# A change to a kernel

A Trainium2 kernel in raw Bass. Each change is traced through the code before it is run; then its result is given, and at the end why.

## The inputs

From the reference program:

~~~python
kernel_name = 'mk_gnn_ffn_d1_gnn_r8_4c6cfe'
~~~

The reference program's inputs, by name, type and shape:

~~~text
x: float32 [384, 1024]
src: int32 [6144]
dst: int32 [6144]
edge_type_5: int32 [6144]
L0_gnn_edge_type_weights: float32 [4]
L0_gnn_wq: float32 [1024, 1024]
L0_gnn_bq: float32 [1024]
L0_gnn_wk: float32 [1024, 1024]
L0_gnn_bk: float32 [1024]
L0_gnn_wv: float32 [1024, 1024]
L0_gnn_bv: float32 [1024]
L0_gnn_wiq: float32 [1024, 1024]
L0_gnn_biq: float32 [1024]
L0_gnn_wik: float32 [1024, 1024]
L0_gnn_bik: float32 [1024]
L0_gnn_wiv: float32 [1024, 1024]
L0_gnn_biv: float32 [1024]
L0_gnn_wo: float32 [1024, 1024]
L0_gnn_bo: float32 [1024]
L0_ffn_clip_x: float32 [1]
L0_ffn_clip_down: float32 [1]
L0_ffn_w_gate: float32 [352, 1024]
L0_ffn_w_up: float32 [352, 1024]
L0_ffn_w_down: float32 [1024, 352]
~~~

## The kernel

This version passes the check below. Parts that the changes do not touch are left out, as marked.

~~~python
from contextlib import ExitStack
import concourse.bass as bass
from concourse import mybir
P = 128
ALU = mybir.AluOpType
ACT = mybir.ActivationFunctionType
AX = mybir.AxisListType
F32 = mybir.dt.float32
F32R = mybir.dt.float32r
BF16 = mybir.dt.bfloat16
F16 = mybir.dt.float16
I32 = mybir.dt.int32
RING = 4
AHEAD = 2
LAYERS = 4
ROUND = 1.5 * 2.0 ** 23
QMAX = 127.0
NO_EDGE = -1.0e30
EPS = 1e-5
HEADS = 16
FEATURE_MAJOR = 5
FFN_JOBS = [("gate_up", 0), ("gate_up", 1), ("gate_up", 2), ("down", 0), ("down", 1)]
def gnn_ffn(nc, x, weights, bias_cols, bo, edge_cols, edge_rows, type_weights, clips, w_gate_up, w_down, layers, out):
    N, F = x.shape
    NT = N // P
    KT = F // P
    HALF = F // 2
    D = F // HEADS
    EC = edge_cols.shape[2]
    SPAN = P // 2
    IT = w_gate_up.shape[0] // 2
    I = w_down.shape[2]
    SCALE = float(D) ** -0.5
    UNITS = weights.shape[0]
    GROUPS = KT // RING
    assert NT == 3 and KT == 8 and D == 64 and UNITS == 7 * KT and IT * P <= N
    assert EC % (2 * LAYERS) == 0 and EC <= 64 and 4 * (EC + 1) < 2 ** 20
    with ExitStack() as ctx:
        def sb(name, shape, dt, stack=ctx):
            return stack.enter_context(nc.sbuf_tensor(name, shape, dt))
        def sem(name):
            return ctx.enter_context(nc.semaphore(name))
        bank = [ctx.enter_context(nc.psum_tensor(f"bank{b}", [P, 512], F32)) for b in range(8)]
        rows = sb("rows", [P, NT, F], F32)
# ... lines 45 to 50 left out
            classes = sb("classes", [P, NT, N], F32, early)
        downT = sb("downT", [P, IT, F], BF16)
        ident = sb("ident", [P, P], F32)
        ident_b = sb("ident_b", [P, P], BF16)
        ones = sb("ones", [P, P], F32)
        bias = sb("bias", [P, 6, KT], F32)
        bo_all = sb("bo_all", [P, F], F32)
        stats = sb("stats", [P, NT, 2, 6], F32)
        mean_var = sb("mean_var", [P, NT, 2], F32)
        newton = sb("newton", [P, 6, NT], F32)
        neg_max = sb("neg_max", [P, 2, NT], F32)
        row_sum = sb("row_sum", [P, 2, NT], F32)
        row_inv = sb("row_inv", [P, 2, NT], F32)
        type_w = sb("type_w", [P, 5, 4], F32)
        clip = sb("clip", [P, 4, 2], F32)
        gate_up_scale = sb("gate_up_scale", [P, IT, 2], F32)
        down_scale = sb("down_scale", [P, KT], F32)
        q_inv = sb("q_inv", [P, 4], F32)
        extremes = sb("extremes", [P, NT, 2, 2], F32)
        top = sb("top", [P, 24], F32)
        act_scale = sb("act_scale", [P, 2, IT], F32)
        cell_value = sb("cell_value", [P, 2, EC], I32)
        staged = [sb(f"staged{b}", [P, 2, LAYERS], I32) for b in range(2)]
        with ExitStack() as early:
            key_parts = sb("key_parts", [P, 2, 192], I32, early)
            keys = sb("keys", [P, 192], F32, early)
            same = sb("same", [P, SPAN // KT, P - 1], BF16, early)
            overridden = sb("overridden", [P, SPAN], BF16, early)
            edge_i = sb("edge_i", [P, 3, EC], I32, early)
            edge_f = sb("edge_f", [P, 3, EC], F32, early)
            edge_value = sb("edge_value", [P, 3, EC], F32, early)
            edge_cell = sb("edge_cell", [P, EC], F32, early)
            alive = sb("alive", [P, EC], F32, early)
            spare_cell = sb("spare_cell", [P, 1], F32, early)
        with ExitStack() as late:
# ... lines 86 to 88 left out
            hidden = sb("hidden", [P, IT, N], F32, late)
            hqT = sb("hqT", [P, IT, N], BF16, late)
            diagonals = sb("diagonals", [P, F], F32, late)
            spread = sb("spread", [P, F], F32, late)
        k2_hi = sb("k2_hi", [P, KT, N], F32R)
        k2_lo = sb("k2_lo", [P, KT, N], F32R)
        q2_hi = sb("q2_hi", [P, KT, N], F32R)
        q2_lo = sb("q2_lo", [P, KT, N], F32R)
        with ExitStack() as late:
            normed2 = sb("normed2", [P, NT, F], F32, late)
            ffn_out = sb("ffn_out", [P, NT, F], F32, late)
        xT_hi = sb("xT_hi", [P, KT, N], F32R)
        xT_lo = sb("xT_lo", [P, KT, N], F32R)
        v2_hi = xT_hi[:].rearrange("p a b -> p (a b)").rearrange("p (m f) -> p m f", m=NT)
# ... lines 103 to 105 left out
        yT_hi = sb("yT_hi", [P, KT, N], F32R)
        yT_lo = sb("yT_lo", [P, KT, N], F32R)
# ... lines 108 to 117 left out
        bo_landed = sem("bo_landed")
# ... lines 119 to 143 left out
        norm_ready = sem("norm_ready")
        norm_last_ready = sem("norm_last_ready")
# ... lines 146 to 149 left out
        lo_split = sem("lo_split")
        unit_done = sem("unit_done")
        y_hi_ready = sem("y_hi_ready")
        y_ready = sem("y_ready")
        ffn_scaled = sem("ffn_scaled")
        ffn_rounded = sem("ffn_rounded")
        ffn_turned = sem("ffn_turned")
        ffn_ready = sem("ffn_ready")
        v2_done = sem("v2_done")
        v2_hi_ready = sem("v2_hi_ready")
        v2_ready = sem("v2_ready")
        scores_done = sem("scores_done")
        scored = sem("scored")
        exp_ready = sem("exp_ready")
        inv_ready = sem("inv_ready")
        probs_ready = sem("probs_ready")
        probs_turned = sem("probs_turned")
        pT_hi_ready = sem("pT_hi_ready")
# ... lines 168 to 171 left out
        residual_ready = sem("residual_ready")
# ... lines 173 to 189 left out
        spread_done = sem("spread_done")
        spread_ready = sem("spread_ready")
        ffn_out_ready = sem("ffn_out_ready")
        out_first = sem("out_first")
        out_second = sem("out_second")
        stored = sem("stored")
        WO_TAILS = (3, 7)
        layer_rows = (mask, classes, picked[0], picked[1])
        GATE_UP_BANKS = ((0, 1, 2), (3, 4, 5))
        TURN_ORDER = (0, 1, 3, 4, 2, 5)
        ACT_PIECES = (0, 2, 3, 5)
        ACT_LAST = (4, 5)
        DVE_ORDER = (1, 0, 2, 4, 3, 5)
        V2_BANKS = ((0, 1, 2), (5, 6, 3))
        def piece(n):
            c, m = n // NT, n % NT
            return slice(0, P), slice(4 * c, 4 * c + 4), slice(m * P, (m + 1) * P)
        def unit(p, g, r):
            return g * RING + (p * KT + r)
        block = ctx.enter_context(nc.Block())
        @block.sync
        def _(sp):
            for m in range(NT):
                sp.dma_start(rows[:, m, :], x.rearrange("(m p) f -> p m f", p=P)[:, m, :]).then_inc(x_landed[m], 16)
            for r in range(RING):
                sp.dma_start(raw[r][:], weights[r]).then_inc(w_landed[r], 16)
# ... lines 216 to 220 left out
            for g in range(2):
                sp.dma_start(ffn_raw[:, g * F:(g + 1) * F], w_gate_up[g]).then_inc(ffn_first_landed, 16)
            sp.dma_start(bo_all[:], bo.partition_broadcast(P)).then_inc(bo_landed, 16)
            with sp.Fori(1, UNITS // RING) as g:
                for r in range(RING):
                    sp.wait_ge(hi_split, g * RING + (r + 1 - RING))
                    sp.wait_ge(lo_split, g * RING + (r + 1 - RING))
                    sp.dma_start(raw[r][:], weights[bass.ds(g * RING + r, 1)].rearrange("a p f -> (a p) f")) \
                        .then_inc(w_landed[r], 16)
# ... lines 230 to 236 left out
        def _(pool):
            steps = [0]
            def step(ins):
                ins.then_inc(pool_step, 1)
                steps[0] += 1
                pool.wait_ge(pool_step, steps[0])
# ... lines 243 to 263 left out
            def load_ffn(j):
                kind, t = FFN_JOBS[j]
                pool.wait_ge(ffn_rounded, j)
                if kind == "gate_up":
                    for g in range(2):
                        pool.dma_start(ffn_raw[:, g * F:(g + 1) * F], w_gate_up[2 * t + g]).then_inc(ffn_landed, 16)
                else:
                    for g in range(2):
                        pool.dma_start(ffn_raw[:, 2 * g * I:(2 * g + 2) * I].rearrange("p (t i) -> p t i", t=2),
                                       w_down[4 * t + 2 * g:4 * t + 2 * g + 2].rearrange("t p i -> p t i")) \
                            .then_inc(ffn_landed, 16)
            def ffn_integers(j):
                width, tiles = (F, 2) if FFN_JOBS[j][0] == "gate_up" else (I, 4)
                pool.wait_ge(ffn_scaled, j + 1)
                for g in range(tiles):
                    s = slice(g * width, (g + 1) * width)
                    step(pool.tensor_scalar(ffn_raw[:, s], ffn_raw[:, s], q_inv[:, g:g + 1], ROUND, ALU.mult, ALU.add))
                if j:
                    pool.wait_ge(ffn_turned, j)
                s = slice(0, tiles * width)
                pool.tensor_scalar(ffn_int[:, s], ffn_raw[:, s], -ROUND, 1.0, ALU.add, ALU.mult) \
                    .then_inc(ffn_rounded, 1)
            def tail(p, g, r):
                n = (r + AHEAD) % RING
                pool.wait_ge(hi_split, unit(p, g, r) + (AHEAD + 1))
                pool.tensor_tensor(w_lo[n][:], raw[n][:], w_hi[n][:].bitcast(F32), ALU.subtract).then_inc(lo_split, 1)
            with pool.Fori(0, GROUPS) as g:
                for r in range(RING):
                    tail(0, g, r)
            ffn_integers(0)
            load_ffn(1)
            pool.wait_ge(cells_ready, 1)
            pool.wait_ge(layers_cleared, 16 * LAYERS)
            pool.sem_inc(edges_staged, 1)
            def write_chunks(i, first):
                for b in range(2):
                    pool.tensor_copy(staged[b][:], cell_value[:, :, bass.ds(i * (2 * LAYERS) + b * LAYERS, LAYERS)]) \
                        .then_inc(edges_staged, 1)
                    pool.wait_ge(edges_staged, i * 2 + b + 2)
                    for g in range(LAYERS):
                        if b or not first:
                            pool.wait_ge(written[g], (i * 2 + b) * 16)
                        pool.sem_inc(chunk_turn, 1)
                        pool.indirect_dma_start(layers[g], bass.IndirectOffsetOnAxis(ap=staged[b][:, 0, g:g + 1], axis=0),
                                                staged[b][:, 1, g:g + 1], None).then_inc(written[g], 16)
            write_chunks(0, True)
            with pool.Fori(1, EC // (2 * LAYERS)) as i:
                write_chunks(i, False)
            for g in range(LAYERS):
                pool.wait_ge(written[g], 16 * (EC // LAYERS))
                pool.dma_start(layer_rows[g][:].bitcast(I32),
                               layers[g][0:N * N, :].rearrange("(m p n) o -> p m (n o)", p=P, n=N)) \
                    .then_inc(layers_landed, 16)
            pool.wait_ge(norm_ready, NT - 1)
            pool.wait_ge(norm_last_ready, 1)
            pool.wait_ge(bo_landed, 16)
            for m in range(NT):
                pool.tensor_tensor(rows[:, m, :], rows[:, m, :], bo_all[:], ALU.add).then_inc(residual_ready, 1)
            def add_picked(j):
                pool.wait_ge(picked_ready, j + 1)
                if j:
                    pool.wait_ge(picked_used, j)
                pool.tensor_tensor(mask[:], mask[:], picked[j % 2][:], ALU.add).then_inc(picked_used, 1)
            for j in range(1, 3):
                ffn_integers(j)
                load_ffn(j + 1)
            for j in range(4):
                add_picked(j)
            pool.wait_ge(picked_used, 4)
            pool.sem_inc(mask_ready, 1)
            ffn_integers(3)
            load_ffn(4)
            ffn_integers(4)
            for h in range(HEADS):
                for m in range(NT):
                    pool.wait_ge(inv_ready, NT * h + m + 1)
                    pool.tensor_scalar(probs[h % 2][:, m, :], probs[h % 2][:, m, :], row_inv[:, h % 2, m:m + 1], 1.0,
                                       ALU.mult, ALU.mult).then_inc(probs_ready, 1)
                if h in WO_TAILS:
                    u = WO_TAILS.index(h)
                    pool.wait_ge(lo_split, unit(6, 0, AHEAD + u))
                    tail(6, 0, u)
            pool.wait_ge(scored, NT * HEADS)
            for t in range(KT):
                pool.tensor_scalar(diagonals[:, t * P:(t + 1) * P], ident[:], down_scale[:, t:t + 1], 1.0,
                                   ALU.mult, ALU.mult).then_inc(diagonals_ready, 1)
            for n in DVE_ORDER:
                if n in ACT_LAST:
                    continue
                at = piece(n)
                pool.wait_ge(x_clipped, DVE_ORDER.index(n) + 1)
                pool.tensor_scalar(xqT[at], turned[at], -ROUND, 1.0, ALU.add, ALU.mult).then_inc(xq_ready, 1)
            for m in range(NT):
                pool.wait_ge(ffn_out_ready, m + 1)
# ... lines 358 to 360 left out
        def _(pe):
            def three(out_ap, a_hi, a_lo, b_hi, b_lo, first, last):
                pe.matmul(out_ap, a_hi, b_hi, start=first, stop=False)
                pe.matmul(out_ap, a_hi, b_lo, start=False, stop=False)
                return pe.matmul(out_ap, a_lo, b_hi, start=False, stop=last)
# ... lines 366 to 378 left out
            def project(p):
                src_hi, src_lo = (xT_hi, xT_lo) if p % 2 == 0 else (yT_hi, yT_lo)
                with pe.Fori(0, GROUPS) as g:
                    for r in range(RING):
                        u = unit(p, g, r)
                        pe.wait_ge(lo_split, u + 1)
                        pe.wait_ge(y_ready, u + 1)
                        for k in range(KT):
                            if p == 0 and r == 0 and k % 4 == 0:
                                pe.wait_ge(xT_ready, 2 * NT if k else 2 * NT - 1)
                            if p % 2 and r == 0 and k > KT - RING:
                                pe.wait_ge(y_ready, (p - 1) * KT + k + 1 + RING)
                            s = slice(k * P, (k + 1) * P)
                            mm = three(bank[r][:, 0:N], w_hi[r][:, s], w_lo[r][:, s], src_hi[:, k, :], src_lo[:, k, :],
                                       k == 0, k == KT - 1)
                        mm.then_inc(unit_done, 1)
# ... lines 395 to 409 left out
                        for q in range(4):
                            c = (4 * (it % 2) + q) * P
                            mm = pe.transpose(into[0:w, c:c + P], ffn_int[:, q * I + it * P:q * I + it * P + w],
                                              ident_b[:])
                mm.then_inc(ffn_turned, 1)
            def scores(h):
                a, c = slice(h % 2 * D, (h % 2 + 1) * D), h // 2
                for m in range(NT):
                    if h:
                        pe.wait_ge(scored, NT * (h - 1) + m + 1)
                    else:
                        pe.wait_ge(v2_ready, m + 1)
                    n = slice(m * P, (m + 1) * P)
                    three(bank[m][:, 0:N], q2_hi[a, c, n], q2_lo[a, c, n], k2_hi[a, c, :], k2_lo[a, c, :],
                          True, True).then_inc(scores_done, 1)
            project(0)
            pe.wait_ge(compared, 2 * KT + 1)
            pe.matmul(bank[4][0:SPAN, 0:EC], overridden[0:EC, :], ident_b[0:EC, 0:EC], start=True, stop=True)
            pe.matmul(bank[4][64:64 + SPAN, 0:EC], overridden[64:64 + EC, :], ident_b[64:64 + EC, 64:64 + EC],
                      start=True, stop=True).then_inc(dead_ready, 1)
            project(1)
            turn_ffn(0)
# ... lines 432 to 436 left out
            for h in range(2):
                for r in range(RING):
                    pe.wait_ge(lo_split, unit(5, h, r) + 1)
                    for b in range(2):
                        k = 2 * r + b
                        if h == 0:
                            pe.wait_ge(y_ready, 4 * KT + k + 1 + RING)
                        s = slice(b * HALF, (b + 1) * HALF)
                        for m in range(NT):
                            if h == 0 and k == 0:
                                pe.wait_ge(y_ready, 4 * KT + RING + m + 1 + RING)
                            n = slice(m * P, (m + 1) * P)
                            mm = three(bank[V2_BANKS[h][m]][:], yT_hi[:, k, n], yT_lo[:, k, n],
# ... lines 450 to 456 left out
            def turn_probs(h):
                if h:
                    pe.wait_ge(pT_ready, NT * h)
                else:
                    pe.wait_ge(v2_ready, 2 * NT)
                    pe.wait_ge(ffn_ready, 10)
                for m in range(NT):
                    pe.wait_ge(probs_ready, NT * h + m + 1)
                    for c in range(NT):
                        mm = pe.transpose(bank[3 + c][:, m * P:(m + 1) * P], probs[h % 2][:, m, c * P:(c + 1) * P],
                                          ident[:])
                mm.then_inc(probs_turned, 1)
            def values(h):
                first = h // 2 * 2 * D
                width = D * (1 + h % 2)
                if h >= 2:
                    pe.wait_ge(o_ready, h - 1)
                for c in range(NT):
                    pe.wait_ge(pT_ready, NT * h + c + 1)
                    mm = three(bank[6 + h % 2][0:width, 0:N], v2_hi[:, c, first:first + width],
                               v2_lo[:, c, first:first + width], pT_hi[:, c, :], pT_lo[:, c, :], c == 0, c == NT - 1)
                mm.then_inc(values_done, 1)
# ... lines 479 to 520 left out
            def keep_warm(count):
                for _ in range(count):
                    pe.matmul(bank[7][:, 0:IT * P], gate_upT[:, 0, 0, 0:P], gate_upT[:, 0, 0, :], start=True, stop=True)
            def top_as_row(n):
                pe.wait_ge(top_ready, n + 1)
                pe.transpose(bank[7][0:1, 0:P], top[:, n:n + 1], ident[:]).then_inc(top_row, 1)
            def spread_top(n):
                pe.wait_ge(top_one, n + 1)
                pe.matmul(bank[6][:, n:n + 1], ones[0:1, :], top[0:1, 2 + n:3 + n], start=True, stop=True) \
                    .then_inc(top_all, 1)
# ... lines 531 to 543 left out
            def gate_up(g, t, blocks):
                for k in blocks:
                    mm = pe.matmul(bank[GATE_UP_BANKS[g][t]][:, 0:N], gate_upT[:, k, g, t * P:(t + 1) * P],
                                   xqT[:, k, :], start=(k == 0), stop=(k == KT - 1))
                if k == KT - 1:
                    mm.then_inc(gate_up_done, 1)
# ... lines 550 to 572 left out
        def _(act):
            def head(p, g, r):
                n = (r + AHEAD) % RING
                groups = g + (p * GROUPS + (r + AHEAD) // RING)
                act.wait_ge(w_landed[n], groups * 16 + 16)
                act.wait_ge(unit_done, unit(p, g, r) + (AHEAD + 1))
                act.activation(w_hi[n][:], raw[n][:], ACT.Copy).then_inc(hi_split, 1)
            def head_of_first(u):
                act.wait_ge(w_landed[u], 16)
                act.activation(w_hi[u][:], raw[u][:], ACT.Copy).then_inc(hi_split, 1)
            def root(n, m):
                act.wait_ge(var_ready, NT * n + m + 1)
                act.activation(newton[:, 1, m:m + 1], newton[:, 2, m:m + 1], ACT.Sqrt).then_inc(root_ready, 1)
            def normalise(m):
                act.wait_ge(std_ready, m + 1)
                act.activation(normed[:, m, :], rows[:, m, :], ACT.Identity, bias=newton[:, 5, m:m + 1],
                               scale=newton[:, 0, m:m + 1]).then_inc(norm_ready, 1)
# ... lines 590 to 602 left out
            for g in range(LAYERS):
                act.dma_start(layers[g][0:N * N, :].rearrange("(m p n) o -> p m (n o)", p=P, n=N),
                              (picked[0] if g else mask)[:].bitcast(I32)).then_inc(layers_cleared, 16)
            act.wait_ge(consts_landed, 48)
            act.activation(clip[:, 1, :], clip[:, 0, :], ACT.Exp, scale=-1.0).then_inc(softplus_exp, 1)
            act.activation(type_w[:, 1, :], type_w[:, 0, :], ACT.Abs).then_inc(act_step, 1)
            act.wait_ge(act_step, 1)
            act.activation(type_w[:, 2, :], type_w[:, 1, :], ACT.Exp, scale=-1.0).then_inc(act_step, 1)
            act.wait_ge(act_step, 2)
            act.activation(type_w[:, 3, :], type_w[:, 2, :], ACT.Ln, bias=1.0).then_inc(softplus_exp, 1)
            def project(p):
                dst = (yT_hi, q2_hi, yT_hi, k2_hi, yT_hi)[p]
                with act.Fori(0, GROUPS) as g:
                    for r in range(RING):
                        head(p, g, r)
                        act.wait_ge(unit_done, unit(p, g, r) + (1 + RING))
                        act.activation(dst[:, bass.ds(g * RING + r, 1), :].rearrange("p a n -> p (a n)"),
                                       bank[r][:, 0:N], ACT.Identity,
                                       bias=bias[:, p, bass.ds(g * RING + r, 1)]).then_inc(y_hi_ready, 1)
            def take_ffn(j):
                kind, t = FFN_JOBS[j]
                act.wait_ge(ffn_turned, j + 1)
                into = bank[4][:].bitcast(BF16)
                if kind == "gate_up":
                    ins = act.activation(gate_upT[:, :, 0, t * P:(t + 1) * P], into.rearrange("p (k i) -> p k i", k=KT),
                                         ACT.Copy)
                else:
                    ins = act.activation(downT[:, 0:2, 4 * t * P:4 * (t + 1) * P],
                                         into.rearrange("p (t f) -> p t f", t=2), ACT.Copy)
                ins.then_inc(ffn_ready, 1)
            def exponentials(h, tiles):
                b = h % 2
                for m in tiles:
                    act.wait_ge(scored, NT * h + m + 1)
                    act.activation(probs[b][:, m, :], probs[b][:, m, :], ACT.Exp, bias=neg_max[:, b, m:m + 1],
                                   scale=-1.0, accum_out=row_sum[:, b, m:m + 1]).then_inc(exp_ready, 1)
            project(0)
            project(1)
            take_ffn(0)
            project(2)
            project(3)
            take_ffn(1)
            project(4)
            take_ffn(2)
            for h in range(2):
                for r in range(RING):
                    head(5, h, r)
                for m in range(NT):
                    if m < NT - 1:
                        act.wait_ge(v2_done, 2 * h + m + 1)
                    else:
                        act.wait_ge(unit_done, unit(5, h, RING - 1) + 1 + RING)
                    act.activation(v2_hi[:, m, h * HALF:(h + 1) * HALF], bank[V2_BANKS[h][m]][:], ACT.Copy) \
                        .then_inc(v2_hi_ready, 1)
                if h == 0:
                    act.wait_ge(mask_ready, 1)
                take_ffn(3 + h)
                if h == 0:
                    exponentials(0, range(NT))
            def probs_head(h):
                act.wait_ge(probs_turned, h + 1)
                for c in range(NT):
                    act.activation(pT_hi[:, c, :], bank[3 + c][:, 0:N], ACT.Copy).then_inc(pT_hi_ready, 1)
            def output_head(h):
                a = slice(h % 2 * D, (h % 2 + 1) * D)
                act.wait_ge(values_done, h + 1)
                act.activation(yT_hi[a, h // 2, :], bank[6 + h % 2][a, 0:N], ACT.Identity,
                               bias=bias[a, 5, h // 2:h // 2 + 1]).then_inc(o_hi_ready, 1)
            for i in range(1, HEADS + 2):
                if i < HEADS:
                    exponentials(i, range(NT - 1))
                if i <= HEADS:
                    probs_head(i - 1)
                if i in WO_TAILS:
                    head(6, 0, WO_TAILS.index(i))
                if i < HEADS:
                    exponentials(i, (NT - 1,))
                if i >= 2:
                    output_head(i - 2)
            for r in range(2, RING + AHEAD):
                head(6, r // RING, r % RING)
            act.wait_ge(spread_done, 1)
            for b in range(2):
                act.activation(spread[:, b * HALF:(b + 1) * HALF], bank[6 + b][:], ACT.Copy).then_inc(spread_ready, 1)
            for m in range(NT):
                root(1, m)
            act.activation(clip[:, 1, :], clip[:, 0, :], ACT.Sigmoid).then_inc(softplus_exp, 1)
            act.wait_ge(quant_ready, 1)
            for n in ACT_PIECES:
                act.wait_ge(norm2_turned, TURN_ORDER.index(n) + 1)
                act.activation(turned[piece(n)],
                               bank[n][:].rearrange("p (k n) -> p k n", k=4), ACT.Identity, bias=top[:, 8:9],
                               scale=top[:, 6:7]).then_inc(x_rounded, 1)
            for n in ACT_LAST:
                act.wait_ge(x_clipped, DVE_ORDER.index(n) + 1)
                act.activation(xqT[piece(n)], turned[piece(n)], ACT.Identity, bias=top[:, 9:10]).then_inc(xq_last_ready, 1)
            for t in range(IT):
                act.wait_ge(gate_up_done, t + 1)
# ... lines 701 to 703 left out
        def _(dve):
            steps = [0]
            def step(ins):
                ins.then_inc(dve_step, 1)
                steps[0] += 1
                dve.wait_ge(dve_step, steps[0])
            def f32(ap):
                return ap.bitcast(F32)
            def tail(p, g, r):
                n = (r + AHEAD) % RING
                dve.wait_ge(hi_split, unit(p, g, r) + (AHEAD + 1))
                dve.tensor_tensor(w_lo[n][:], raw[n][:], f32(w_hi[n][:]), ALU.subtract).then_inc(lo_split, 1)
            def variance(n, m):
                step(dve.bn_aggr(mean_var[:, m, :], stats[:, m, :, :]))
                dve.tensor_scalar(newton[:, 2, m:m + 1], mean_var[:, m, 1:2], EPS, None, ALU.add).then_inc(var_ready, 1)
            def inverse_std(n, m):
                y, root, v, t, u = (newton[:, i, m:m + 1] for i in range(5))
                dve.wait_ge(root_ready, NT * n + m + 1)
                step(dve.reciprocal(y, root))
                step(dve.scalar_tensor_tensor(out=t, in0=y, scalar=-0.5, in1=y, op0=ALU.mult, op1=ALU.mult))
                step(dve.tensor_tensor(u, t, v, ALU.mult))
                step(dve.scalar_tensor_tensor(out=y, in0=u, scalar=1.5, in1=y, op0=ALU.add, op1=ALU.mult))
            def normalise_last():
                m = NT - 1
                dve.tensor_scalar(normed[:, m, :], rows[:, m, :], mean_var[:, m, 0:1], newton[:, 0, m:m + 1],
                                  ALU.subtract, ALU.mult).then_inc(norm_last_ready, 1)
            def shift(m):
                dve.scalar_tensor_tensor(out=newton[:, 5, m:m + 1], in0=mean_var[:, m, 0:1], scalar=-1.0,
                                         in1=newton[:, 0, m:m + 1], op0=ALU.mult, op1=ALU.mult).then_inc(std_ready, 1)
# ... lines 733 to 744 left out
            for n in range(2 * NT):
# ... lines 746 to 748 left out
                dve.tensor_tensor(xT_lo[at], bank[2 + n][:].rearrange("p (k n) -> p k n", k=4), f32(xT_hi[at]),
                                  ALU.subtract).then_inc(xT_ready, 1)
            dve.wait_ge(edges_landed, 16 * 5)
            dve.wait_ge(edge_consts, 1)
# ... lines 753 to 763 left out
            def project(p, groups=None):
                if groups is None:
                    with dve.Fori(0, GROUPS) as g:
                        project_group(p, g)
                for g in groups or ():
                    project_group(p, g)
            def project_group(p, g):
                dst_lo = (yT_lo, q2_lo, yT_lo, k2_lo, yT_lo)[p]
                dst_hi = (yT_hi, q2_hi, yT_hi, k2_hi, yT_hi)[p]
                for r in range(RING):
                    if p == 0:
                        find_doubles(g, r)
                    else:
                        tail(p, g, r)
                    u = unit(p, g, r)
                    dve.wait_ge(y_hi_ready, u + 1)
                    c = bass.ds(g * RING + r, 1)
                    dve.scalar_tensor_tensor(out=dst_lo[:, c, :].rearrange("p a n -> p (a n)"), in0=bank[r][:, 0:N],
                                             scalar=bias[:, p, c], in1=f32(dst_hi[:, c, :].rearrange("p a n -> p (a n)")),
                                             op0=ALU.add, op1=ALU.subtract).then_inc(y_ready, 1)
            def find_doubles(g, r):
                w = SPAN // KT
                at = g * (RING * w) + r * w
                n = g * (2 * RING) + 2 * r
                own = keys[:, bass.ds(at, w)].unsqueeze(2).to_broadcast([P, w, P - 1])
                later = bass.AP(keys, at + 1, [[keys.shape[1], P], [1, w], [1, P - 1]])
                dve.wait_ge(compared, n + 1)
                dve.tensor_tensor(same[:], own, later, ALU.is_equal).then_inc(compared, 1)
                dve.wait_ge(compared, n + 2)
                dve.tensor_reduce(overridden[:, bass.ds(at, w)], same[:], AX.X, ALU.max).then_inc(compared, 1)
            def masked_max(h):
                b = h % 2
                for m in range(NT):
                    dve.wait_ge(scores_done, NT * h + m + 1)
                    if h >= 2:
                        dve.wait_ge(probs_turned, h - 1)
                    dve.tensor_tensor_reduce(out=probs[b][:, m, :], in0=bank[m][:, 0:N], in1=mask[:, m, :],
                                             scale=-SCALE, scalar=3.0e38, op0=ALU.add, op1=ALU.min,
                                             accum_out=neg_max[:, b, m:m + 1]).then_inc(scored, 1)
            def inverse_sums(h, tiles):
                b = h % 2
                for m in tiles:
                    dve.wait_ge(exp_ready, NT * h + m + 1)
                    dve.reciprocal(row_inv[:, b, m:m + 1], row_sum[:, b, m:m + 1]).then_inc(inv_ready, 1)
            def pick(j):
                if j >= 2:
                    dve.wait_ge(picked_used, j - 1)
                dve.tensor_scalar(picked[j % 2][:], classes[:], 2.0 ** 23 + j, type_w[:, 4, j:j + 1],
                                  ALU.is_equal, ALU.mult).then_inc(picked_ready, 1)
            def ffn_scales(j):
                kind, t = FFN_JOBS[j]
                if j:
                    dve.wait_ge(ffn_landed, 32 * j)
                else:
                    dve.wait_ge(ffn_first_landed, 32)
                if kind == "gate_up":
                    view, scale = ffn_raw[:].rearrange("p (t f) -> p t f", t=2), gate_up_scale[:, t, :]
                else:
                    view = ffn_raw[:, 0:4 * I].rearrange("p (t i) -> p t i", t=4)
                    scale = down_scale[:, 4 * t:4 * t + 4]
                n = view.shape[1]
                step(dve.tensor_reduce(scale, view, AX.X, ALU.max, apply_absolute_value=True))
                step(dve.tensor_scalar(scale, scale, 1e-30, 1.0 / QMAX, ALU.max, ALU.mult))
                dve.reciprocal(q_inv[:, 0:n], scale).then_inc(ffn_scaled, 1)
            def take_ffn(j):
                kind, t = FFN_JOBS[j]
                dve.wait_ge(ffn_turned, j + 1)
                into = bank[7][:].bitcast(BF16)
                if kind == "gate_up":
                    ins = dve.tensor_copy(gate_upT[:, :, 1, t * P:(t + 1) * P], into.rearrange("p (k i) -> p k i", k=KT))
                else:
                    w = I - 2 * P
                    ins = dve.tensor_copy(downT[0:w, 2, 4 * t * P:4 * (t + 1) * P], into[0:w, 0:4 * P])
                ins.then_inc(ffn_ready, 1)
            ffn_scales(0)
            project(0)
            dve.wait_ge(dead_ready, 1)
            step(dve.tensor_scalar(alive[:], bank[4][:, 0:EC], -1.0, 1.0, ALU.mult, ALU.add))
            step(dve.tensor_tensor(edge_cell[:], edge_cell[:], alive[:], ALU.mult))
            dve.tensor_scalar(cell_value[:, 0, :], edge_cell[:], spare_cell[:], None, ALU.add).then_inc(cells_ready, 1)
            dve.wait_ge(softplus_exp, 2)
            step(dve.tensor_scalar(type_w[:, 4, :], type_w[:, 0, :], 0.0, None, ALU.max))
# ... lines 846 to 850 left out
            step(dve.memset(top[:, 9:10], -ROUND))
            dve.wait_ge(lo_split, KT + AHEAD)
            project(1)
            take_ffn(0)
            ffn_scales(1)
            project(2)
            project(3, range(GROUPS // 2))
            dve.wait_ge(layers_landed, 16 * LAYERS)
            dve.tensor_tensor(picked[0][:], picked[0][:], picked[1][:], ALU.max)
            step(dve.tensor_tensor(classes[:], classes[:], mask[:], ALU.max))
            step(dve.tensor_tensor(classes[:], classes[:], picked[0][:], ALU.max))
            step(dve.tensor_scalar(mask[:], classes[:], 0.0, NO_EDGE, ALU.is_equal, ALU.mult))
            project(3, range(GROUPS // 2, GROUPS))
# ... lines 864 to 891 left out
            def probs_tail(h):
                for c in range(NT):
                    dve.wait_ge(pT_hi_ready, NT * h + c + 1)
                    dve.tensor_tensor(pT_lo[:, c, :], bank[3 + c][:, 0:N], f32(pT_hi[:, c, :]), ALU.subtract) \
                        .then_inc(pT_ready, 1)
            def output_tail(h):
                a = slice(h % 2 * D, (h % 2 + 1) * D)
                dve.wait_ge(o_hi_ready, h + 1)
                dve.scalar_tensor_tensor(out=yT_lo[a, h // 2, :], in0=bank[6 + h % 2][a, 0:N],
                                         scalar=bias[a, 5, h // 2:h // 2 + 1], in1=f32(yT_hi[a, h // 2, :]),
                                         op0=ALU.add, op1=ALU.subtract).then_inc(o_ready, 1)
            for i in range(1, HEADS + 3):
                if i < HEADS:
# ... lines 905 to 907 left out
                if i < HEADS:
                    inverse_sums(i, range(NT - 1))
                if i <= HEADS:
                    probs_tail(i - 1)
                if i < HEADS:
                    inverse_sums(i, (NT - 1,))
            dve.wait_ge(lo_split, unit(6, 0, AHEAD + len(WO_TAILS)))
            for r in range(len(WO_TAILS), RING + AHEAD):
                tail(6, r // RING, r % RING)
            def normalise(m):
                dve.tensor_scalar(normed2[:, m, :], rows[:, m, :], mean_var[:, m, 0:1], newton[:, 0, m:m + 1],
                                  ALU.subtract, ALU.mult).then_inc(norm2_ready, 1)
            for h in range(2):
                for m in range(NT):
                    s = slice(h * HALF, (h + 1) * HALF)
                    if h == 0 and m == NT - 1:
                        dve.wait_ge(unit_done, unit(6, 0, RING - 1) + 1 + RING)
                    else:
                        dve.wait_ge(wo_done, (NT - 1) * h + m + 1)
                    dve.wait_ge(residual_ready, NT)
                    step(dve.tensor_tensor_reduce(out=rows[:, m, s], in0=bank[3 * h + m][:], in1=rows[:, m, s], scale=1.0,
                                                  scalar=-3.0e38, op0=ALU.add, op1=ALU.max,
# ... lines 930 to 943 left out
            def top_of_row(n):
                dve.wait_ge(top_row, n + 1)
                dve.tensor_reduce(top[0:1, 2 + n:3 + n], bank[7][0:1, 0:P], AX.X, ALU.max).then_inc(top_one, 1)
            def scale_from_top(n):
                dve.wait_ge(top_all, n + 1)
                step(dve.tensor_scalar(top[:, 4 + n:5 + n], bank[6][:, n:n + 1], clip[:, 3, n:n + 1], 1.0 / QMAX,
                                       ALU.mult, ALU.mult))
                dve.reciprocal(top[:, 6 + n:7 + n], top[:, 4 + n:5 + n]).then_inc(quant_ready, 1)
                dve.wait_ge(quant_ready, n + 1)
            def clip_rounded(ap):
                return dve.tensor_scalar(ap, ap, ROUND + QMAX, ROUND - QMAX - 1.0, ALU.min, ALU.max)
# ... lines 955 to 1001 left out
def kernel(x, src, dst, edge_type_5, L0_gnn_edge_type_weights, L0_gnn_wq, L0_gnn_bq, L0_gnn_wk, L0_gnn_bk, L0_gnn_wv,
# ... lines 1003 to 1007 left out
    N, F = x.shape
    KT = F // P
    EC = src.shape[0] // P
    def block_units(w):
        return np.asarray(w).reshape(KT, P, KT, P).transpose(0, 3, 2, 1).reshape(KT, P, F)
    def half_units(w):
        return np.asarray(w).reshape(2, F // 2, KT // 2, 2, P).transpose(0, 2, 4, 3, 1).reshape(KT, P, F)
    def row_tiles(w):
        w = np.asarray(w)
        tiles = -(-w.shape[0] // P)
        return np.pad(w, ((0, tiles * P - w.shape[0]), (0, 0))).reshape(tiles, P, w.shape[1])
# ... lines 1019 to 1037 left out
    args = [nc.dram_tensor(name, a.shape, mybir.dt.from_np(a.dtype), kind="ExternalInput").ap()
            for name, a in arrays.items()]
    out = nc.dram_tensor("out_rows", (N, F), F32, kind="ExternalOutput").ap()
    layers = [nc.dram_tensor(f"layer{g}", (N * N + P, 1), mybir.dt.int32, kind="Internal").ap() for g in range(LAYERS)]
    gnn_ffn(nc, *args, layers, out)
    result = run_bass_kernel_spmd(nc, [arrays], core_ids=[0])
    return result.results[0]["out_rows"]
~~~

## The check

Each version is built for the chip and then run in the instruction-level simulator with its race detector on. The run must end, and the outputs must be finite and agree with the reference within bounds. A version can fail by a data race, a semaphore race, a deadlock, NaN or inf, wrong values, a read of memory that it has not written, or a refusal by the build. The simulator fills memory that was never written with NaN and refuses most reads of bytes that still belong to an earlier tile. The race detector takes semaphore waits and drains, with what follows from them, as order. Queue order serves between TensorE's matmuls and transposes, except in the row-tile case below; on another engine it does not order a compute instruction's write after an earlier compute instruction's read, whatever the distance. It also counts as data races, when nothing orders them, two engines on one PSUM bank and 32-partition quadrant, reads included; two matmuls from different row tiles of one tiling mode into one bank and quadrant; and two Pool instructions in which different Q7 cores both read or both write the same 16 partitions, the cores being counted from each operand's start partition. A wait on an engine's compute instruction covers its earlier compute instructions. Most reads of SBUF or PSUM bytes last written under another tensor's name are refused, padding included.

## Change 1, to the kernel above

~~~diff
--- before.py
+++ after.py
@@ -54,7 +54,6 @@
         ident_b = sb("ident_b", [P, P], BF16)
         ones = sb("ones", [P, P], F32)
         bias = sb("bias", [P, 6, KT], F32)
-        bo_all = sb("bo_all", [P, F], F32)
         stats = sb("stats", [P, NT, 2, 6], F32)
         mean_var = sb("mean_var", [P, NT, 2], F32)
         newton = sb("newton", [P, 6, NT], F32)
@@ -69,6 +68,7 @@
         extremes = sb("extremes", [P, NT, 2, 2], F32)
         top = sb("top", [P, 24], F32)
         act_scale = sb("act_scale", [P, 2, IT], F32)
+        k2_twice = [sb(f"k2_twice{b}", [P, N], F32R) for b in range(2)]
         cell_value = sb("cell_value", [P, 2, EC], I32)
         staged = [sb(f"staged{b}", [P, 2, LAYERS], I32) for b in range(2)]
         with ExitStack() as early:
@@ -76,6 +76,7 @@
             keys = sb("keys", [P, 192], F32, early)
             same = sb("same", [P, SPAN // KT, P - 1], BF16, early)
             overridden = sb("overridden", [P, SPAN], BF16, early)
+            bo_all = sb("bo_all", [P, F], F32, early)
             edge_i = sb("edge_i", [P, 3, EC], I32, early)
             edge_f = sb("edge_f", [P, 3, EC], F32, early)
             edge_value = sb("edge_value", [P, 3, EC], F32, early)
@@ -92,8 +93,7 @@
             spread = sb("spread", [P, F], F32, late)
         k2_hi = sb("k2_hi", [P, KT, N], F32R)
         k2_lo = sb("k2_lo", [P, KT, N], F32R)
-        q2_hi = sb("q2_hi", [P, KT, N], F32R)
-        q2_lo = sb("q2_lo", [P, KT, N], F32R)
+        q2 = [sb(f"q2_{b}", [P, KT, N], F32R) for b in range(2)]
         with ExitStack() as late:
             normed2 = sb("normed2", [P, NT, F], F32, late)
             ffn_out = sb("ffn_out", [P, NT, F], F32, late)
@@ -158,6 +158,7 @@
         v2_done = sem("v2_done")
         v2_hi_ready = sem("v2_hi_ready")
         v2_ready = sem("v2_ready")
+        k2_doubled = [sem(f"k2_doubled{b}") for b in range(2)]
         scores_done = sem("scores_done")
         scored = sem("scored")
         exp_ready = sem("exp_ready")
@@ -193,13 +194,13 @@
         out_first = sem("out_first")
         out_second = sem("out_second")
         stored = sem("stored")
-        WO_TAILS = (3, 7)
         layer_rows = (mask, classes, picked[0], picked[1])
         GATE_UP_BANKS = ((0, 1, 2), (3, 4, 5))
         TURN_ORDER = (0, 1, 3, 4, 2, 5)
         ACT_PIECES = (0, 2, 3, 5)
         ACT_LAST = (4, 5)
         DVE_ORDER = (1, 0, 2, 4, 3, 5)
+        HALVES = (slice(0, D), slice(D, 2 * D))
         V2_BANKS = ((0, 1, 2), (5, 6, 3))
         def piece(n):
             c, m = n // NT, n % NT
@@ -292,6 +293,11 @@
                     tail(0, g, r)
             ffn_integers(0)
             load_ffn(1)
+            pool.wait_ge(norm_ready, NT - 1)
+            pool.wait_ge(norm_last_ready, 1)
+            pool.wait_ge(bo_landed, 16)
+            for m in range(NT):
+                pool.tensor_tensor(rows[:, m, :], rows[:, m, :], bo_all[:], ALU.add).then_inc(residual_ready, 1)
             pool.wait_ge(cells_ready, 1)
             pool.wait_ge(layers_cleared, 16 * LAYERS)
             pool.sem_inc(edges_staged, 1)
@@ -314,11 +320,6 @@
                 pool.dma_start(layer_rows[g][:].bitcast(I32),
                                layers[g][0:N * N, :].rearrange("(m p n) o -> p m (n o)", p=P, n=N)) \
                     .then_inc(layers_landed, 16)
-            pool.wait_ge(norm_ready, NT - 1)
-            pool.wait_ge(norm_last_ready, 1)
-            pool.wait_ge(bo_landed, 16)
-            for m in range(NT):
-                pool.tensor_tensor(rows[:, m, :], rows[:, m, :], bo_all[:], ALU.add).then_inc(residual_ready, 1)
             def add_picked(j):
                 pool.wait_ge(picked_ready, j + 1)
                 if j:
@@ -339,10 +340,6 @@
                     pool.wait_ge(inv_ready, NT * h + m + 1)
                     pool.tensor_scalar(probs[h % 2][:, m, :], probs[h % 2][:, m, :], row_inv[:, h % 2, m:m + 1], 1.0,
                                        ALU.mult, ALU.mult).then_inc(probs_ready, 1)
-                if h in WO_TAILS:
-                    u = WO_TAILS.index(h)
-                    pool.wait_ge(lo_split, unit(6, 0, AHEAD + u))
-                    tail(6, 0, u)
             pool.wait_ge(scored, NT * HEADS)
             for t in range(KT):
                 pool.tensor_scalar(diagonals[:, t * P:(t + 1) * P], ident[:], down_scale[:, t:t + 1], 1.0,
@@ -413,15 +410,17 @@
                                               ident_b[:])
                 mm.then_inc(ffn_turned, 1)
             def scores(h):
-                a, c = slice(h % 2 * D, (h % 2 + 1) * D), h // 2
+                a, c = HALVES[h % 2], h // 2
+                pe.wait_ge(k2_doubled[h % 2], 32 * (h // 2 + 1))
                 for m in range(NT):
                     if h:
                         pe.wait_ge(scored, NT * (h - 1) + m + 1)
                     else:
                         pe.wait_ge(v2_ready, m + 1)
                     n = slice(m * P, (m + 1) * P)
-                    three(bank[m][:, 0:N], q2_hi[a, c, n], q2_lo[a, c, n], k2_hi[a, c, :], k2_lo[a, c, :],
-                          True, True).then_inc(scores_done, 1)
+                    pe.matmul(bank[m][:, 0:N], q2[h % 2][:, c, n], k2_twice[h % 2][:], start=True, stop=False)
+                    pe.matmul(bank[m][:, 0:N], q2[h % 2][a, c, n], k2_lo[a, c, :], start=False, stop=True) \
+                        .then_inc(scores_done, 1)
             project(0)
             pe.wait_ge(compared, 2 * KT + 1)
             pe.matmul(bank[4][0:SPAN, 0:EC], overridden[0:EC, :], ident_b[0:EC, 0:EC], start=True, stop=True)
@@ -611,14 +610,20 @@
             act.wait_ge(act_step, 2)
             act.activation(type_w[:, 3, :], type_w[:, 2, :], ACT.Ln, bias=1.0).then_inc(softplus_exp, 1)
             def project(p):
-                dst = (yT_hi, q2_hi, yT_hi, k2_hi, yT_hi)[p]
                 with act.Fori(0, GROUPS) as g:
                     for r in range(RING):
                         head(p, g, r)
                         act.wait_ge(unit_done, unit(p, g, r) + (1 + RING))
-                        act.activation(dst[:, bass.ds(g * RING + r, 1), :].rearrange("p a n -> p (a n)"),
-                                       bank[r][:, 0:N], ACT.Identity,
-                                       bias=bias[:, p, bass.ds(g * RING + r, 1)]).then_inc(y_hi_ready, 1)
+                        c = bass.ds(g * RING + r, 1)
+                        def result(dst, of):
+                            return act.activation(dst[of, c, :].rearrange("p a n -> p (a n)"), bank[r][of, 0:N],
+                                                  ACT.Identity, bias=bias[of, p, c])
+                        if p == 1:
+                            for half, of in enumerate(HALVES):
+                                ins = result(q2[half], of)
+                        else:
+                            ins = result(k2_hi if p == 3 else yT_hi, slice(0, P))
+                        ins.then_inc(y_hi_ready, 1)
             def take_ffn(j):
                 kind, t = FFN_JOBS[j]
                 act.wait_ge(ffn_turned, j + 1)
@@ -630,6 +635,14 @@
                     ins = act.activation(downT[:, 0:2, 4 * t * P:4 * (t + 1) * P],
                                          into.rearrange("p (t f) -> p t f", t=2), ACT.Copy)
                 ins.then_inc(ffn_ready, 1)
+            def double_k2(h):
+                if h >= 2:
+                    act.wait_ge(scores_done, NT * (h - 1))
+                else:
+                    act.wait_ge(y_hi_ready, 4 * KT)
+                for to in HALVES:
+                    act.dma_start(k2_twice[h % 2][to, :].bitcast(F32), k2_hi[HALVES[h % 2], h // 2, :].bitcast(F32)) \
+                        .then_inc(k2_doubled[h % 2], 16)
             def exponentials(h, tiles):
                 b = h % 2
                 for m in tiles:
@@ -640,7 +653,10 @@
             project(1)
             take_ffn(0)
             project(2)
+            act.wait_ge(residual_ready, NT)
             project(3)
+            double_k2(0)
+            double_k2(1)
             take_ffn(1)
             project(4)
             take_ffn(2)
@@ -659,6 +675,7 @@
                 take_ffn(3 + h)
                 if h == 0:
                     exponentials(0, range(NT))
+                    double_k2(2)
             def probs_head(h):
                 act.wait_ge(probs_turned, h + 1)
                 for c in range(NT):
@@ -671,14 +688,17 @@
             for i in range(1, HEADS + 2):
                 if i < HEADS:
                     exponentials(i, range(NT - 1))
+                    if i + 2 < HEADS:
+                        double_k2(i + 2)
                 if i <= HEADS:
                     probs_head(i - 1)
-                if i in WO_TAILS:
-                    head(6, 0, WO_TAILS.index(i))
                 if i < HEADS:
                     exponentials(i, (NT - 1,))
                 if i >= 2:
                     output_head(i - 2)
+                if i == HEADS:
+                    for r in range(2):
+                        head(6, 0, r)
             for r in range(2, RING + AHEAD):
                 head(6, r // RING, r % RING)
             act.wait_ge(spread_done, 1)
@@ -768,8 +788,6 @@
                 for g in groups or ():
                     project_group(p, g)
             def project_group(p, g):
-                dst_lo = (yT_lo, q2_lo, yT_lo, k2_lo, yT_lo)[p]
-                dst_hi = (yT_hi, q2_hi, yT_hi, k2_hi, yT_hi)[p]
                 for r in range(RING):
                     if p == 0:
                         find_doubles(g, r)
@@ -778,9 +796,19 @@
                     u = unit(p, g, r)
                     dve.wait_ge(y_hi_ready, u + 1)
                     c = bass.ds(g * RING + r, 1)
-                    dve.scalar_tensor_tensor(out=dst_lo[:, c, :].rearrange("p a n -> p (a n)"), in0=bank[r][:, 0:N],
-                                             scalar=bias[:, p, c], in1=f32(dst_hi[:, c, :].rearrange("p a n -> p (a n)")),
-                                             op0=ALU.add, op1=ALU.subtract).then_inc(y_ready, 1)
+                    def result_tail(dst, to, heads, of):
+                        return dve.scalar_tensor_tensor(out=dst[to, c, :].rearrange("p a n -> p (a n)"),
+                                                        in0=bank[r][of, 0:N], scalar=bias[of, p, c],
+                                                        in1=f32(heads[of, c, :].rearrange("p a n -> p (a n)")),
+                                                        op0=ALU.add, op1=ALU.subtract)
+                    if p == 1:
+                        for half, of in enumerate(HALVES):
+                            ins = result_tail(q2[half], HALVES[1 - half], q2[half], of)
+                    elif p == 3:
+                        ins = result_tail(k2_lo, slice(0, P), k2_hi, slice(0, P))
+                    else:
+                        ins = result_tail(yT_lo, slice(0, P), yT_hi, slice(0, P))
+                    ins.then_inc(y_ready, 1)
             def find_doubles(g, r):
                 w = SPAN // KT
                 at = g * (RING * w) + r * w
@@ -854,6 +882,7 @@
             take_ffn(0)
             ffn_scales(1)
             project(2)
+            dve.wait_ge(residual_ready, NT)
             project(3, range(GROUPS // 2))
             dve.wait_ge(layers_landed, 16 * LAYERS)
             dve.tensor_tensor(picked[0][:], picked[0][:], picked[1][:], ALU.max)
@@ -911,8 +940,10 @@
                     probs_tail(i - 1)
                 if i < HEADS:
                     inverse_sums(i, (NT - 1,))
-            dve.wait_ge(lo_split, unit(6, 0, AHEAD + len(WO_TAILS)))
-            for r in range(len(WO_TAILS), RING + AHEAD):
+                if i == HEADS:
+                    for r in range(2):
+                        tail(6, 0, r)
+            for r in range(2, RING + AHEAD):
                 tail(6, r // RING, r % RING)
             def normalise(m):
                 dve.tensor_scalar(normed2[:, m, :], rows[:, m, :], mean_var[:, m, 0:1], newton[:, 0, m:m + 1],
~~~

### Trace

1. The hunks in order.
- `bo_all` [P,1024] F32 leaves the permanent list.
- `k2_twice[0..1]` [P,384] F32R joins the permanent list.
- `bo_all` reappears inside `early`.
- `q2_hi`/`q2_lo` become `q2[0..1]`, with the same shapes.
- Semaphores `k2_doubled[0..1]` are added, `WO_TAILS` goes and `HALVES` comes.
- Pool: the residual add moves before `cells_ready`, and the `tail(6,0,u)` calls are removed.
- PE `scores`: three matmuls become two, with a wait on `k2_doubled`.
- ACT: `project` splits p=1 by halves, `double_k2` is added, there is a `residual_ready` wait before `project(3)`, and heads 6,0,0 and 6,0,1 move to i=16.
- DVE: the p=1 tail is written across halves, there is a `residual_ready` wait, and tails 6,0,0 and 6,0,1 run at i=16.

2. Space. The permanent list loses 4096 bytes and gains 2·1536 = 3072, so it shrinks by 1024. The closed `early` stack shares its bytes with what is allocated later. With EC=48 it holds about 1536+768+2032+128+4096+3·576+2·192+4 = 10676 bytes. `k2_hi` takes 8·384·4 = 12288 bytes from the same start. So `early` with `bo_all` fits under `k2_hi`, and k2 and q2 together are as large as before.

3. Who overwrites `bo_all`? The first printed tensor over it is `k2_hi`, written in ACT `project(3)`. Just before stands `act.wait_ge(residual_ready, NT)`, and Pool increments `residual_ready` on each of the three adds that read `bo_all`. Pool waited on `bo_landed` first, so the DMA write is ordered too. `q2` begins 24576 bytes into the region, so p=1 cannot touch `bo_all`. DVE waits as well before `k2_lo`. The three unprinted `late` lines share the region with k2 and q2, so they cannot hold anything live across project(3).

4. Can the moved add hang or race? It waits on `norm_ready` 2, `norm_last_ready` 1 and `bo_landed` 16. The first two are the completed reads of `rows` by ACT (m=0,1) and DVE (m=2). The bo DMA precedes SP's loop. Pool's preceding `load_ffn(1)` needs only its own `ffn_rounded` 1, which needs `ffn_scaled` 1, the first DVE job in the printed tail. None of these needs p=3, so the new waits on ACT and DVE form no cycle. The second-norm reader still waits `residual_ready` NT.

5. The q2 contents. ACT writes `q2[0][0:64]` and `q2[1][64:128]` as the hi parts. DVE half 0 reads bank and bias on 0:64 and `q2[0][0:64]`, and writes `q2[0][64:128]`. Half 1 reads 64:128 and writes `q2[1][0:64]`. All 128 partitions of both tensors get filled for each c. Is an output in another partition half legal? The Trainium skill treats the output's start quadrant separately from the inputs' and only describes holding. Its hang condition concerns two SBUF tensor inputs in different quadrants; here `in0` is PSUM, while `in1` and the scalar share a start. The inputs are aligned with each other.

6. Counts in p=1. ACT increments `y_hi_ready` on the second activation only, one per unit, and a wait covers the earlier one. DVE increments `y_ready` on its second instruction. ACT's reads of bank r are therefore complete before DVE's begin, and PE's next write of bank r comes after both. The totals per projection remain 8.

7. The arithmetic in `scores`. For h=0, the first product contracts 128 rows: rows 0:64 are q_hi against k_hi, rows 64:128 are q_lo against k_hi. For h=1, rows 64:128 are hi and 0:64 lo, and both halves of `k2_twice[1]` are `k2_hi[64:128, 0]`. The second matmul adds q_hi·k_lo on slice `a`. Those are the same three products as before. start=True comes first and the next accumulates.

8. Is a 128-row matmul followed by a 64-row one in the same bank a row-tile conflict? The check names different row tiles of one tiling mode. These have different modes: the first spans the whole array. The second in head 0 is at row 0, in head 1 at row 64, and consecutive heads on bank m are separated by `scored`. No pair within one mode is left unordered. The Trainium skill says matmuls start and complete in program order, so the accumulation lands second.

9. `double_k2(0)` and `double_k2(1)` wait `y_hi_ready` 32 = 4·8. That is ACT's own count, so the last `k2_hi` write is complete before the DMA reads it. Each call gives 16+16 on `k2_doubled[b]`, and PE waits 32 for h=0 and h=1. `double_k2(2)` waits `scores_done` 3: head 0 has read `k2_twice[0]`, and PE already passed its wait for 32. Increments 33..64 therefore cannot meet the earlier wait. Middle trip, h=9: waits 24, meaning heads 0..7 are done, and slot 1 was last read by head 7; PE waits 32·5=160. Last, h=15 at i=13: waits 42, heads 0..13 done; PE waits 256. Both DMAs of a pair share a semaphore, but PE waits for the full total, so partial completions do no harm.

10. Can the `scores_done` wait on ACT hang? At i it needs 3(i+1), that is head i tile 2. ACT has just seen `scored` for head i tile 1. PE's tile 2 needs only `scored` 3i, already reached, and nothing stands between tiles on PE. So it arrives. `scores(i+2)` then needs ACT to have entered iteration i, which needs PE's `turn_probs(i-2)` and `values(i-3)`. The PE head loop is left out; a staggered order matching ACT's has both earlier.

11. DMA form. Source and destination are both bitcast to F32, so no cast is asked of the ACT queue. The Trainium skill confines casting DMAs to GpSimd. Both sides are [64,384] starting at partition 0 or 64. Does a F32-typed write feeding a F32R matmul operand pass the build? The bytes were produced by an F32R activation, so the values are already rounded; the Trainium skill does not say whether the builder tracks this. That stays a small open risk.

12. The units of p=6. `head(6,0,0)` handles unit 50, slot 2: `unit_done` ≥ 51 means unit 46 is done (offset RING), and `w_landed[2]` ≥ 208. It raises `hi_split` to 51. DVE `tail(6,0,0)` waits 51 and raises `lo_split` to 51. Then r=1 handles unit 51, and range(2,6) units 52..55, for a total of 56. The removed Pool waits on `lo_split` ordered Pool behind DVE; with all later increments on DVE none is needed. Pool's project-0 increments are before DVE's `lo_split` wait of 10. SP's load of unit 54 waits both splits ≥ 51, met at i=16.

13. Can DVE at i=16 hang on `hi_split` 51? ACT gives it after `output_head(14)`, which needs `values(14)`: `pT_ready` 45, and `o_ready` 13 = output_tail(12). ACT also needs `probs_head(15)`, which needs `turn_probs(15)` and Pool's scaling; DVE made the inverses at i=15. The `output_tail` call is in left-out lines, but the loop to i=18 fits a lag of three, giving output_tail(12) at i=15. No cycle shows.

14. End of life. Pool writes `diagonals`, from the `late` stack that begins over `k2_hi`, after `scored` 48. Every DMA read of `k2_hi` precedes a PE wait, then `scores_done`, then `scored`. The reads are covered.

15. Weighing. No printed line gives a fault. The riskiest new access is the DMA rewriting `k2_twice[h % 2]` under PE's reads, closed by `act.wait_ge(scores_done, NT * (h - 1))`. What remains is the build's view of the F32 DMA feeding F32R operands and the unprinted PE loop. The forecast is a pass.

Verdict before the run: it passes the check (chance of passing: 79 in 100).

### Result

The version passed the check.

## Why change 1 passed

A near version failed with a data race:

~~~text
RaceCondition: Serialization hazard (Pool instruction with Q7 core 4 writing SBUF partitions 64-79 then Pool instruction with Q7 core 0 writing SBUF partitions 64-79): the earlier instruction is Pool instruction #128 and engine Pool is only synchronized with Pool instructions through #127 when the current instruction issues; two Q7 cores both reading, or both writing, the same 16 SBUF partitions at the same time can corrupt data and hang the Pool engine (seen on trn2 hardware). Make the Pool engine wait for the earlier instruction's completion before it issues the current one.
Earlier instruction:
[cut]
~~~

From that version to this one (the hunks that bear on the fault; 4 others are left out):

~~~diff
--- before.py
+++ after.py
@@ -336,23 +336,9 @@
             load_ffn(4)
             ffn_integers(4)
-            def double_k2(h):
-                if h >= 2:
-                    pool.wait_ge(scores_done, NT * (h - 1))
-                else:
-                    pool.wait_ge(y_ready, 4 * KT + RING)
-                for to in HALVES:
-                    ins = pool.tensor_copy(k2_twice[h % 2][to, :], k2_hi[HALVES[h % 2], h // 2, :].bitcast(F32))
-                ins.then_inc(k2_doubled, 1)
-            def normalise_probs(h):
+            for h in range(HEADS):
                 for m in range(NT):
                     pool.wait_ge(inv_ready, NT * h + m + 1)
                     pool.tensor_scalar(probs[h % 2][:, m, :], probs[h % 2][:, m, :], row_inv[:, h % 2, m:m + 1], 1.0,
                                        ALU.mult, ALU.mult).then_inc(probs_ready, 1)
-            double_k2(0)
-            double_k2(1)
-            for h in range(HEADS):
-                normalise_probs(h)
-                if h + 2 < HEADS:
-                    double_k2(h + 2)
             pool.wait_ge(scored, NT * HEADS)
             for t in range(KT):
@@ -650,4 +636,12 @@
                                          into.rearrange("p (t f) -> p t f", t=2), ACT.Copy)
                 ins.then_inc(ffn_ready, 1)
+            def double_k2(h):
+                if h >= 2:
+                    act.wait_ge(scores_done, NT * (h - 1))
+                else:
+                    act.wait_ge(y_hi_ready, 4 * KT)
+                for to in HALVES:
+                    act.dma_start(k2_twice[h % 2][to, :].bitcast(F32), k2_hi[HALVES[h % 2], h // 2, :].bitcast(F32)) \
+                        .then_inc(k2_doubled[h % 2], 16)
             def exponentials(h, tiles):
                 b = h % 2
@@ -662,4 +656,6 @@
             act.wait_ge(residual_ready, NT)
             project(3)
+            double_k2(0)
+            double_k2(1)
             take_ffn(1)
             project(4)
~~~

The easiest place to break is the doubling of `k2_hi` into both halves of `k2_twice`, which needs writes starting at partition 64. Here `act.dma_start(k2_twice[h % 2][to, :].bitcast(F32), ...)` does it, so no Q7 core computes it. PE waits for `32 * (h // 2 + 1)`, the full count of both DMAs. `act.wait_ge(scores_done, NT * (h - 1))` keeps a refill behind the slot's last reader.

The near version used `pool.tensor_copy(k2_twice[h % 2][to, :], ...)`. By the check's rule, cores count from the operand's start partition, and the message's pair, core 4 and then core 0 on partitions 64-79, fits it. A full-height Pool instruction therefore writes partitions 64-79 with core 4, while the copy with `to` = 64:128 writes them with core 0. Pool was synchronised only through #127, one short of the earlier instruction #128. The message does not name the pair. Likely it is the last `tensor_scalar` of `ffn_integers(4)`, which increments `ffn_rounded` with no Pool wait behind it, against the second copy of `double_k2(0)`. Different bytes do not help, because the rule concerns cores on the same partitions.

In the passing version the printed Pool head loop keeps only full-height `tensor_scalar` instructions starting at partition 0, so each 16 partitions stay with one core. The message says the hazard was seen on trn2; this kernel on a chip is not run.

The trace in hindsight. The forecast was right. Step 9 decided it: the refill waits of 3, 24 and 42 and PE's 32, 160 and 256 all recount correctly. 

The trace never asked which Q7 cores Pool instructions use, so it did not see why the doubling sits on the ACT queue. The result settles step 11's doubt for the build and simulator in this kernel: this SBUF-to-SBUF DMA bitcast to F32 may feed the F32R operand.

Step 10 leaned on the unprinted PE head loop and step 13 on the unprinted `output_tail` call. Step 14's "over `k2_hi`" depends on the left-out `late` lines, though its wait on `scored` covers `k2_hi` reads wherever `diagonals` lies.

To carry over. When a copy between partition halves is added, check which engine runs it: on Pool, an operand starting at partition 64 next to a full-height instruction puts two Q7 cores on the same 16 partitions unless Pool waits for the earlier one to complete. When such a copy is done by DMA into a reused slot, check the full semaphore count at the reader and the wait on the slot's last reader.
